# A change to a kernel

A Trainium2 kernel in raw Bass. Each change is traced through the code before it is run; then its result is given, and at the end why.

## The inputs

From the reference program:

~~~python
kernel_name = 'mk_cond_seq_d1_seqx_r4_5a38b0'
_drawn_inputs = setup_inputs
def setup_inputs(seed: int=0):
    np.random.seed(seed)
    _w = jnp.asarray
    def _rec_inputs():
        import jax
        import jax.numpy as jnp
        _rk = jax.random.key(seed)
        x = -0.0003929 + 0.9999 * jax.random.normal(jax.random.fold_in(_rk, 1), (16, 256, 256), jnp.float32)
        _lenS = 256 - jax.random.randint(jax.random.fold_in(_rk, 7), (16,), 0, max(1, 256 // 4) + 1, jnp.int32)
        _lenS2 = 256 - jax.random.randint(jax.random.fold_in(_rk, 8), (16,), 0, max(1, 256 // 4) + 1, jnp.int32)
        cond_256 = -0.0209273 + 1.04763 * jax.random.normal(jax.random.fold_in(_rk, 11), (16, 64), jnp.float32)
        return (x, cond_256)
    x, cond_256 = _rec_inputs()
    def _L0_cond_setup():
        import jax, jax.numpy as jnp
        import numpy as np
        EPS = 1e-06
        def act_quant(x):
            scale = 127.0 / jnp.clip(jnp.max(jnp.abs(x), axis=-1, keepdims=True), 1e-05, None)
            return jnp.clip(jnp.round(x * scale), -128.0, 127.0) / scale
        def weight_quant(w):
            scale = 1.0 / jnp.clip(jnp.mean(jnp.abs(w)), 1e-05, None)
            return jnp.clip(jnp.round(w * scale), -1.0, 1.0) / scale
        key = jax.random.key(seed)
        k0, k1, k2, k3, k4 = jax.random.split(key, 5)
        B, S, D, FF, C = (4, 1024, 256, 1024, 64)
        return {'x': jax.random.normal(k0, (B, S, D), jnp.float32), 'cond': jax.random.normal(k1, (B, C), jnp.float32), 'norm_w': jax.random.normal(k2, (D, C), jnp.float32) * 0.02, 'up_w': jax.random.normal(k3, (2 * FF, D), jnp.float32) * 0.02, 'down_w': jax.random.normal(k4, (D, FF), jnp.float32) * 0.02}
    _L0_cond_all = _L0_cond_setup()
    _L0_cond_in = {k: v for k, v in _L0_cond_all.items() if k in ('norm_w', 'up_w', 'down_w')}
    del _L0_cond_all
    return {'x': x, 'cond_256': cond_256, 'L0_cond_norm_w': _L0_cond_in['norm_w'], 'L0_cond_up_w': _L0_cond_in['up_w'], 'L0_cond_down_w': _L0_cond_in['down_w']}
def setup_inputs(seed=0):
    import zlib
    import numpy as np
    out = dict(_drawn_inputs(seed))
    spreads = {}
    factors = {'cond_256': 8.0, 'L0_cond_norm_w': 8.0}
    for name, (base, spread) in spreads.items():
        noise = np.random.default_rng([zlib.crc32(name.encode()), seed]).standard_normal(out[name].shape)
        drawn = base * np.exp(spread * noise) if base else spread * noise
        out[name] = jnp.asarray(drawn.astype(out[name].dtype))
    for name, factor in factors.items():
        out[name] = (out[name] * factor).astype(out[name].dtype)
    return out
~~~

## The kernel

This version passes the check below.

~~~python
from contextlib import ExitStack
import concourse.bass as bass
from concourse import mybir
P = 128
F32 = mybir.dt.float32
F32R = mybir.dt.float32r
BF16 = mybir.dt.bfloat16
FP16 = mybir.dt.float16
I32 = mybir.dt.int32
ALU = mybir.AluOpType
ACT = mybir.ActivationFunctionType
AX = mybir.AxisListType
EPS = 1e-6
CLIP = 1e-5
QMAX = 127.0
ROUND = 1.5 * 2.0 ** 23
FP16_BIAS = 1536.0
ROUND_FP16 = ROUND + 0x6600
WARM_UP = 9
RSQRT_SEED = float(0x5F3759DF)
RSQRT_STEPS = 3
def gated_ffn(nc, x_rows, x_cols, cond_norm_t, up_t, down_t, out_rows):
    bodies, _, K, body_tokens = x_cols.shape
    batches, _, per_batch, D = x_rows.shape
    C = cond_norm_t.shape[0]
    UP_BLOCKS, BLOCK = up_t.shape[1], up_t.shape[3]
    HALVES = UP_BLOCKS // 2
    FF = HALVES * BLOCK
    FCH = FF // P
    TILES = body_tokens // P
    ROWS = TILES // per_batch
    TOK = per_batch * P
    assert K * P == D and FCH * P == FF and bodies * ROWS == batches
    with ExitStack() as ctx:
        def sb(name, shape, dt):
            return ctx.enter_context(nc.sbuf_tensor(name, shape, dt))
        def psum(name, shape, dt):
            return ctx.enter_context(nc.psum_tensor(name, shape, dt))
        def sem(name):
            return ctx.enter_context(nc.semaphore(name))
        x_sb = sb("x_sb", [P, batches, per_batch, D], F32)
        xt_sb = sb("xt_sb", [P, bodies, K, body_tokens], F32)
        up_sb = sb("up_sb", [P, UP_BLOCKS, K, BLOCK], F32)
        down_sb = sb("down_sb", [P, FCH, D], F32)
        cond_norm_sb = sb("cond_norm_sb", [C, batches + D], F32)
        cond_sb = cond_norm_sb[:, 0:batches]
        norm_sb = cond_norm_sb[:, batches:batches + D].rearrange("c (k p) -> c k p", k=K)
        up_hi = sb("up_hi", [P, UP_BLOCKS, K, BLOCK], F32R)
        up_lo = sb("up_lo", [P, UP_BLOCKS, K, BLOCK], F32R)
        xs_hi = sb("xs_hi", [P, ROWS, K, TOK], F32R)
        xs_lo = sb("xs_lo", [P, ROWS, K, TOK], F32R)
        down_round = sb("down_round", [P, FCH, D], F32)
        down_abs = sb("down_abs", [P, FCH, D], F32)
        down_q = sb("down_q", [P, FCH, D], BF16)
        h_q = sb("h_q", [P, 2, FCH, P], BF16)
        gelu = sb("gelu", [P, HALVES, BLOCK], F32)
        h = sb("h", [P, 2, FF + 1], F32)
        h_round = sb("h_round", [P, 2, FF], F32)
        h_int = sb("h_int", [P, 2, FF], BF16)
        scale_sb = sb("scale_sb", [P, K, batches], F32)
        ones = sb("ones", [P, P], F32)
        round_bias = sb("round_bias", [P, 1], F32)
        last_round_bias = sb("last_round_bias", [P, 1], F32)
        ident = sb("ident", [P, P], FP16)
        warm = sb("warm", [P, BLOCK], BF16)
        square = sb("square", [P, TILES, D], F32)
        sumsq = sb("sumsq", [P, TILES], F32)
        ms = sb("ms", [P, TILES], F32)
        rs = sb("rs", [P, TILES], F32)
        rs_quant = sb("rs_quant", [P, TILES], F32)
        rs_next = sb("rs_next", [P, TILES], F32)
        newton = sb("newton", [P, TILES], F32)
        absmax = sb("absmax", [P, 1], F32)
        rowmax = sb("rowmax", [P, 2], F32)
        inverse = sb("inverse", [P, 1], F32)
        quant = sb("quant", [P, 2], F32)
        dequant = sb("dequant", [P, 2], F32)
        down_sum = sb("down_sum", [P, 1], F32)
        down_mean = sb("down_mean", [P, 1], F32)
        down_scale = sb("down_scale", [P, 1], F32)
        down_factor = sb("down_factor", [P, 1], F32)
        gate_ps = [psum(f"gate_ps{c}", [P, BLOCK], F32) for c in range(HALVES)]
        val_ps = [psum(f"val_ps{c}", [P, BLOCK], F32) for c in range(HALVES)]
        last_turn_ps = [ps[:, :].bitcast(FP16) for ps in gate_ps]
        setup_ps = psum("setup_ps", [P, 512], F32)
        y_ps = [psum(f"y_ps{n}", [P, 512], F32) for n in range(2)]
        cond_loaded = sem("cond_loaded")
        up_loaded = [[sem(f"up_loaded{n}{k}") for k in range(K)] for n in range(UP_BLOCKS)]
        down_loaded = sem("down_loaded")
        xt_first_loaded = sem("xt_first_loaded")
        x_first_loaded = sem("x_first_loaded")
        xt_loaded = sem("xt_loaded")
        x_loaded = sem("x_loaded")
        stored = sem("stored")
        sp_passed = sem("sp_passed")
        pool_passed = sem("pool_passed")
        ones_ready = sem("ones_ready")
        bias_ready = sem("bias_ready")
        warm_ready = sem("warm_ready")
        ident_zero = sem("ident_zero")
        ident_ready = sem("ident_ready")
        scale_ps_ready = sem("scale_ps_ready")
        scale_ready = sem("scale_ready")
        up_hi_ready = sem("up_hi_ready")
        up_lo_ready = sem("up_lo_ready")
        down_sum_ready = sem("down_sum_ready")
        down_sum_ps_ready = sem("down_sum_ps_ready")
        down_step = sem("down_step")
        down_scale_ready = sem("down_scale_ready")
        down_round_ready = sem("down_round_ready")
        down_clip_ready = sem("down_clip_ready")
        down_q_ready = sem("down_q_ready")
        sumsq_ready = sem("sumsq_ready")
        newton_step = sem("newton_step")
        ms_ready = sem("ms_ready")
        rs_ready = sem("rs_ready")
        xs_hi_ready = sem("xs_hi_ready")
        xs_ready = sem("xs_ready")
        gate_ready = sem("gate_ready")
        val_ready = sem("val_ready")
        gelu_ready = sem("gelu_ready")
        h_ready = sem("h_ready")
        absmax_ready = sem("absmax_ready")
        rowmax_ready = sem("rowmax_ready")
        inverse_ready = sem("inverse_ready")
        quant_ready = sem("quant_ready")
        dequant_ready = sem("dequant_ready")
        round_ready = sem("round_ready")
        h_int_ready = sem("h_int_ready")
        turned = [sem(f"turned{n}") for n in range(2)]
        y_ready = sem("y_ready")
        y_done = sem("y_done")
        last_rounded = [sem(f"last_rounded{c}") for c in range(HALVES)]
        last_turned = [sem(f"last_turned{c}") for c in range(HALVES)]
        last_h_q_ready = [sem(f"last_h_q_ready{c}") for c in range(HALVES)]
        block = ctx.enter_context(nc.Block())
        def wait_alone(engine, semaphore, value, passed):
            engine.wait_ge(semaphore, value)
            engine.sem_inc(passed, 1)
        def of_slot(i, j):
            return i * (TILES // 2) + j // 2
        def before(i, j):
            return (i, j - 1) if j >= 1 else (i - 1, j - 1 + TILES)
        def two_before(i, j):
            return before(*before(i, j))
        @block.sync
        def _(sp):
            def load_body(i):
                sp.wait_ge(xt_loaded, 16 * i)
                sp.wait_ge(x_loaded, 16 * i)
                sp.dma_start(x_sb[:, bass.ds(i * ROWS, ROWS), :, :],
                             x_rows[bass.ds(i * ROWS, ROWS)].rearrange("b p j d -> p b j d"))\
                    .then_inc(x_loaded, 16)
                sp.dma_start(xt_sb[:, bass.ds(i, 1), :, :].rearrange("p o k t -> p (o k t)"),
                             x_cols[bass.ds(i, 1)].rearrange("o p k t -> p (o k t)"))\
                    .then_inc(xt_loaded, 16)
            def store_row(b):
                sp.wait_ge(y_done, (b + 1) * per_batch)
                sp.dma_start(out_rows[bass.ds(b, 1)].rearrange("o p j d -> (o p) (j d)"),
                             x_sb[:, bass.ds(b, 1), :, :].rearrange("p o j d -> p (o j d)")).then_inc(stored, 16)
            def turn(t, slot, reused):
                if reused:
                    wait_alone(sp, y_ready, t - 1, sp_passed)
                wait_alone(sp, h_int_ready, t + 1, sp_passed)
                sp.dma_start_transpose(h_q[:, slot, :, :], h_int[:, slot, :]).then_inc(turned[slot], 16)
            def body(i, first, load, last):
                for j in range(TILES):
                    if not (last and j == TILES - 1):
                        turn(i * TILES + j, j % 2, not (first and j < 2))
                    if j % per_batch == 1 and not (first and j == 1):
                        store_row(i * ROWS + j // per_batch - 1)
                    if load and j == 1:
                        load_body(i + 2)
            sp.dma_start(cond_norm_sb[:, :], cond_norm_t).then_inc(cond_loaded, 16)
            sp.dma_start(xt_sb[:, 0, :, 0:TOK], x_cols[0, :, :, 0:TOK]).then_inc(xt_first_loaded, 16)
            sp.dma_start(x_sb[:, 0, :, :], x_rows[0]).then_inc(x_first_loaded, 16)
            for n in range(UP_BLOCKS):
                for k in range(K):
                    sp.dma_start(up_sb[:, n, k, :], up_t[:, n, k, :]).then_inc(up_loaded[n][k], 16)
            sp.dma_start(down_sb[:, :, :], down_t).then_inc(down_loaded, 16)
            sp.dma_start(xt_sb[:, 0, :, TOK:body_tokens], x_cols[0, :, :, TOK:body_tokens]).then_inc(xt_loaded, 16)
            sp.dma_start(x_sb[:, 1, :, :], x_rows[1]).then_inc(x_loaded, 16)
            load_body(1)
            body(0, True, True, False)
            with sp.Fori(1, bodies - 2) as i:
                body(i, False, True, False)
            body(bodies - 2, False, False, False)
            body(bodies - 1, False, False, True)
            for j in range(per_batch):
                sp.wait_ge(y_done, (batches - 1) * per_batch + j + 1)
                sp.dma_start(out_rows[batches - 1, :, j, :], x_sb[:, batches - 1, j, :]).then_inc(stored, 16)
            sp.wait_ge(stored, 16 * (batches - 1 + per_batch))
        @block.gpsimd
        def _(pool):
            def rsqrt(chain, tiles):
                v, y, w = ms[:, tiles], rs_next[:, tiles], newton[:, tiles]
                steps = 1 + 4 * RSQRT_STEPS
                nc.gpsimd.tensor_scalar(v, sumsq[:, tiles], 1.0 / D, EPS, ALU.mult, ALU.add).then_inc(ms_ready, 1)
                pool_wait(ms_ready, chain + 1)
                nc.gpsimd.tensor_scalar(y.bitcast(I32), v.bitcast(I32), -0.5, RSQRT_SEED, ALU.mult, ALU.add)\
                    .then_inc(newton_step, 1)
                for n in range(RSQRT_STEPS):
                    at = chain * steps + 4 * n
                    pool_wait(newton_step, at + 1)
                    nc.gpsimd.tensor_tensor(w, y, y, ALU.mult).then_inc(newton_step, 1)
                    pool_wait(newton_step, at + 2)
                    nc.gpsimd.tensor_tensor(w, w, v, ALU.mult).then_inc(newton_step, 1)
                    pool_wait(newton_step, at + 3)
                    nc.gpsimd.tensor_scalar(w, w, -0.5, 1.5, ALU.mult, ALU.add).then_inc(newton_step, 1)
                    pool_wait(newton_step, at + 4)
                    nc.gpsimd.tensor_tensor(y, w, y, ALU.mult).then_inc(newton_step, 1)
                pool_wait(newton_step, (chain + 1) * steps)
            def use_rs(tiles):
                nc.gpsimd.tensor_scalar(rs_quant[:, tiles], rs_next[:, tiles], QMAX, None, ALU.mult)\
                    .then_inc(rs_ready, 1)
                nc.gpsimd.tensor_copy(rs[:, tiles], rs_next[:, tiles]).then_inc(rs_ready, 1)
            def pool_wait(semaphore, value):
                wait_alone(pool, semaphore, value, pool_passed)
            nc.gpsimd.memset(round_bias[:, :], ROUND).then_inc(bias_ready, 1)
            nc.gpsimd.memset(last_round_bias[:, :], ROUND_FP16).then_inc(bias_ready, 1)
            nc.gpsimd.memset(warm[:, :], 0.0).then_inc(warm_ready, 1)
            nc.gpsimd.memset(ones[:, :], 1.0).then_inc(ones_ready, 1)
            nc.gpsimd.memset(ident[:, :], 0.0).then_inc(ident_zero, 1)
            pool.wait_ge(ident_zero, 1)
            nc.gpsimd.affine_select(out=ident[:, :], in_=ident[:, :], compare_op=ALU.not_equal, fill=1.0,
                                    base=0, pattern=[[-1, P]], channel_multiplier=1).then_inc(ident_ready, 1)
            early, late = slice(0, TILES // 2), slice(TILES // 2, TILES)
            pool.wait_ge(sumsq_ready, TILES // 2)
            rsqrt(0, early)
            use_rs(early)
            pool.wait_ge(down_loaded, 16)
            pool.wait_ge(down_scale_ready, 1)
            nc.gpsimd.tensor_scalar(down_round[:, :, :], down_sb[:, :, :], down_scale[:, :], ROUND,
                                    ALU.mult, ALU.add).then_inc(down_round_ready, 1)
            pool.wait_ge(sumsq_ready, TILES)
            rsqrt(1, late)
            use_rs(late)
            with pool.Fori(1, bodies) as i:
                pool_wait(sumsq_ready, (i + 1) * TILES)
                rsqrt(i + 1, slice(0, TILES))
                pool_wait(quant_ready, i * TILES - TILES // 2)
                use_rs(early)
                pool_wait(quant_ready, i * TILES)
                use_rs(late)
        @block.tensor
        def _(pe):
            def parts(b_slot, j):
                tokens = slice((j % per_batch) * P, (j % per_batch + 1) * P)
                for k in range(K):
                    yield k, xs_hi[:, b_slot, k, tokens], up_hi
                    yield k, xs_hi[:, b_slot, k, tokens], up_lo
                    yield k, xs_lo[:, b_slot, k, tokens], up_hi
            def up_product(out, j, n, done, wait_parts):
                every = list(parts(j // per_batch, j))
                for m, (k, x_part, up_part) in enumerate(every):
                    if wait_parts and m % (len(every) // K) == 0:
                        pe.wait_ge(up_lo_ready, n * K + k + 1)
                    mm = nc.tensor.matmul(out[:, :], x_part, up_part[:, n, k, :],
                                          start=(m == 0), stop=(m == len(every) - 1))
                mm.then_inc(done, 1)
            def gate_half(i, j, c, first):
                t = i * TILES + j
                if not (first and j == 0):
                    pe.wait_ge(gelu_ready, HALVES * (t - 1) + c + 1)
                up_product(gate_ps[c], j, 2 * c, gate_ready, first and j == 0)
            def val_half(i, j, c, first):
                t = i * TILES + j
                if not (first and j == 0):
                    pe.wait_ge(h_ready, HALVES * (t - 1) + c + 1)
                up_product(val_ps[c], j, 2 * c + 1, val_ready, first and j == 0)
            def down_product(i, j, reused):
                t, slot = i * TILES + j, j % 2
                pe.wait_ge(turned[slot], 16 * (of_slot(i, j) + 1))
                if reused:
                    pe.wait_ge(y_done, t - 1)
                for n in range(FCH):
                    mm = nc.tensor.matmul(y_ps[slot][:, 0:D], h_q[:, slot, n, :], down_q[:, n, :],
                                          start=(n == 0), stop=(n == FCH - 1))
                mm.then_inc(y_ready, 1)
            def body(i, first):
                for j in range(TILES):
                    t = i * TILES + j
                    if j % per_batch == 0:
                        pe.wait_ge(xs_ready, i * ROWS + j // per_batch + 1)
                    gate_half(i, j, 0, first)
                    val_half(i, j, 0, first)
                    if first and j == 1:
                        pe.wait_ge(ones_ready, 1)
                        pe.wait_ge(down_sum_ready, 1)
                        nc.tensor.matmul(setup_ps[:, 0:1], ones[:, :], down_sum[:, :], start=True, stop=True)\
                            .then_inc(down_sum_ps_ready, 1)
                    gate_half(i, j, 1, first)
                    if not (first and j < 2):
                        if first and j == 2:
                            pe.wait_ge(down_q_ready, 1)
                        down_product(*two_before(i, j), not (first and j < 4))
                    val_half(i, j, 1, first)
            pe.wait_ge(cond_loaded, 16)
            for k in range(K):
                mm = nc.tensor.matmul(setup_ps[:, k * batches:(k + 1) * batches], norm_sb[:, k, :], cond_sb,
                                      start=True, stop=True)
            mm.then_inc(scale_ps_ready, 1)
            pe.wait_ge(warm_ready, 1)
            for n in range(WARM_UP):
                nc.tensor.matmul(y_ps[0][:, :], warm[:, 0:P], warm[:, :], start=True, stop=True)
            body(0, True)
            with pe.Fori(1, bodies) as i:
                body(i, False)
            down_product(bodies - 1, TILES - 2, True)
            pe.wait_ge(ident_ready, 1)
            slot = (TILES - 1) % 2
            low = h_round[:, slot, :].bitcast(FP16).rearrange("p (f two) -> p f two", two=2)[:, :, 0]
            half = FCH // HALVES
            for c in range(HALVES):
                pe.wait_ge(last_rounded[c], 1)
                for n in range(half):
                    f = c * half + n
                    mm = nc.tensor.transpose(last_turn_ps[c][:, n * P:(n + 1) * P], low[:, f * P:(f + 1) * P],
                                             ident[:, :])
                mm.then_inc(last_turned[c], 1)
            pe.wait_ge(y_done, bodies * TILES - 2)
            for c in range(HALVES):
                pe.wait_ge(last_h_q_ready[c], 1)
                for n in range(half):
                    f = c * half + n
                    mm = nc.tensor.matmul(y_ps[slot][:, 0:D], h_q[:, slot, f, :], down_q[:, f, :],
                                          start=(f == 0), stop=(f == FCH - 1))
            mm.then_inc(y_ready, 1)
        @block.scalar
        def _(act):
            def sum_of_squares(i, j):
                row = x_sb[:, bass.ds(i * ROWS + j // per_batch, 1), j % per_batch, :]\
                    .rearrange("p o d -> p (o d)")
                nc.scalar.activation(square[:, j, :], row, ACT.Square,
                                     accum_out=sumsq[:, j:j + 1]).then_inc(sumsq_ready, 1)
            def gelu_half(i, j, c, first):
                t = i * TILES + j
                act.wait_ge(gate_ready, HALVES * t + c + 1)
                if c == 0 and j in (0, TILES // 2):
                    act.wait_ge(rs_ready, 4 * i + (2 if j == 0 else 4))
                if not (first and j == 0):
                    act.wait_ge(h_ready, HALVES * (t - 1) + c + 1)
                nc.scalar.activation(gelu[:, c, :], gate_ps[c][:, :], ACT.Gelu,
                                     scale=rs[:, j:j + 1]).then_inc(gelu_ready, 1)
            def round_rows(t, slot, reused):
                act.wait_ge(quant_ready, t + 1)
                if reused:
                    act.wait_ge(h_int_ready, t - 1)
                nc.scalar.activation(h_round[:, slot, :], h[:, slot, 0:FF], ACT.Identity,
                                     scale=quant[:, slot:slot + 1], bias=round_bias[:, :])\
                    .then_inc(round_ready, 1)
            def body(i, first, last):
                for j in range(TILES):
                    t = i * TILES + j
                    if j == 2 and not last:
                        act.wait_ge(x_loaded, 16 * (i + 2))
                        act.wait_ge(ms_ready, i + 2)
                    gelu_half(i, j, 0, first)
                    if not (first and j == 0):
                        round_rows(t - 1, (j - 1) % 2, not (first and j < 3))
                    if j == 2 and not last:
                        for n in range(TILES):
                            sum_of_squares(i + 1, n)
                    if first and j == 1:
                        act.wait_ge(x_loaded, 16)
                        for n in range(TILES // 2, TILES):
                            sum_of_squares(i, n)
                    gelu_half(i, j, 1, first)
                    if first and j == 0:
                        act.wait_ge(down_loaded, 16)
                        nc.scalar.activation(down_abs[:, :, :], down_sb[:, :, :], ACT.Abs,
                                             accum_out=down_sum[:, :]).then_inc(down_sum_ready, 1)
                    if first and j == 1:
                        act.wait_ge(down_clip_ready, 1)
                        nc.scalar.activation(down_q[:, :, :], down_round[:, :, :], ACT.Copy, bias=-ROUND)\
                            .then_inc(down_q_ready, 1)
            act.wait_ge(bias_ready, 1)
            nc.scalar.activation(gelu[:, 0, 0:1], round_bias[:, :], ACT.Gelu)
            act.wait_ge(x_first_loaded, 16)
            for j in range(TILES // 2):
                sum_of_squares(0, j)
            for n in range(UP_BLOCKS):
                for k in range(K):
                    act.wait_ge(up_loaded[n][k], 16)
                    nc.scalar.activation(up_hi[:, n, k, :], up_sb[:, n, k, :], ACT.Copy).then_inc(up_hi_ready, 1)
            body(0, True, False)
            with act.Fori(1, bodies - 1) as i:
                body(i, False, False)
            body(bodies - 1, False, True)
            last = bodies * TILES - 1
            slot = last % 2
            act.wait_ge(quant_ready, last + 1)
            act.wait_ge(h_int_ready, last - 1)
            nc.scalar.activation(h_round[:, slot, 0:BLOCK], h[:, slot, 0:BLOCK], ACT.Identity,
                                 scale=quant[:, slot:slot + 1], bias=last_round_bias[:, :])\
                .then_inc(last_rounded[0], 1)
            act.wait_ge(last_turned[0], 1)
            act.wait_ge(y_ready, last - 1)
            nc.scalar.activation(h_q[:, slot, 0:FCH // HALVES, :].rearrange("p n t -> p (n t)"),
                                 last_turn_ps[0][:, 0:BLOCK], ACT.Copy, bias=-FP16_BIAS)\
                .then_inc(last_h_q_ready[0], 1)
        @block.vector
        def _(dve):
            def scaled_parts(i, row, reused):
                b = i * ROWS + row
                if reused:
                    dve.wait_ge(xt_loaded, 16 * (i + 1))
                if reused:
                    dve.wait_ge(val_ready, (b - ROWS + 1) * per_batch * HALVES)
                tokens = slice(row * TOK, (row + 1) * TOK)
                for k in range(K):
                    xt = xt_sb[:, bass.ds(i, 1), k, tokens].rearrange("p o t -> p (o t)")
                    nc.vector.tensor_scalar(xs_hi[:, row, k, :], xt, scale_sb[:, k, bass.ds(b, 1)], None, ALU.mult)\
                        .then_inc(xs_hi_ready, 1)
                for k in range(K):
                    xt = xt_sb[:, bass.ds(i, 1), k, tokens].rearrange("p o t -> p (o t)")
                    dve.wait_ge(xs_hi_ready, b * K + k + 1)
                    ins = nc.vector.scalar_tensor_tensor(xs_lo[:, row, k, :], xt, scale_sb[:, k, bass.ds(b, 1)],
                                                         xs_hi[:, row, k, :].bitcast(F32), ALU.mult, ALU.subtract)
                ins.then_inc(xs_ready, 1)
            def h_half(i, j, c, first):
                t = i * TILES + j
                slot = j % 2
                columns = slice(c * BLOCK, (c + 1) * BLOCK)
                dve.wait_ge(val_ready, HALVES * t + c + 1)
                dve.wait_ge(gelu_ready, HALVES * t + c + 1)
                if c == 0 and not (first and j < 2):
                    dve.wait_ge(round_ready, t - 1)
                nc.vector.tensor_tensor(h[:, slot, columns], val_ps[c][:, :], gelu[:, c, :], ALU.mult)\
                    .then_inc(h_ready, 1)
                dve.wait_ge(h_ready, HALVES * t + c + 1)
                if c == 0:
                    nc.vector.tensor_reduce(h[:, slot, FF:FF + 1], h[:, slot, columns], AX.X, ALU.max,
                                            apply_absolute_value=True).then_inc(absmax_ready, 1)
                else:
                    dve.wait_ge(absmax_ready, HALVES * t + 1)
                    nc.vector.tensor_reduce(absmax[:, :], h[:, slot, BLOCK:FF + 1], AX.X, ALU.max,
                                            apply_absolute_value=True).then_inc(absmax_ready, 1)
            def row_factors(i, j):
                t = i * TILES + j
                slot = j % 2
                dve.wait_ge(absmax_ready, HALVES * (t + 1))
                nc.vector.tensor_scalar(rowmax[:, slot:slot + 1], absmax[:, :], rs[:, j:j + 1], CLIP, ALU.mult, ALU.max)\
                    .then_inc(rowmax_ready, 1)
                if j in (0, TILES // 2):
                    dve.wait_ge(rs_ready, 4 * i + (2 if j == 0 else 4))
                dve.wait_ge(rowmax_ready, t + 1)
                nc.vector.reciprocal(inverse[:, :], rowmax[:, slot:slot + 1]).then_inc(inverse_ready, 1)
                dve.wait_ge(inverse_ready, t + 1)
                nc.vector.tensor_tensor(quant[:, slot:slot + 1], rs_quant[:, j:j + 1], inverse[:, :], ALU.mult)\
                    .then_inc(quant_ready, 1)
            def row_results(t, slot):
                nc.vector.tensor_scalar(dequant[:, slot:slot + 1], rowmax[:, slot:slot + 1], down_factor[:, :],
                                        None, ALU.mult).then_inc(dequant_ready, 1)
            def integers(i, j, reused):
                t, slot = i * TILES + j, j % 2
                dve.wait_ge(round_ready, t + 1)
                if reused:
                    dve.wait_ge(turned[slot], 16 * of_slot(i, j))
                nc.vector.tensor_scalar(h_int[:, slot, :], h_round[:, slot, :], -ROUND, None, ALU.add)\
                    .then_inc(h_int_ready, 1)
            def result(i, j):
                t = i * TILES + j
                row = x_sb[:, bass.ds(i * ROWS + j // per_batch, 1), j % per_batch, :]\
                    .rearrange("p o d -> p (o d)")
                dve.wait_ge(y_ready, t + 1)
                dve.wait_ge(dequant_ready, t + 1)
                nc.vector.scalar_tensor_tensor(row, y_ps[j % 2][:, 0:D], dequant[:, j % 2:j % 2 + 1], row,
                                               ALU.mult, ALU.add).then_inc(y_done, 1)
            def body(i, first, last):
                for j in range(TILES):
                    t = i * TILES + j
                    h_half(i, j, 0, first)
                    if not (first and j == 0):
                        integers(*before(i, j), not (first and j < 3))
                        row_results(t - 1, (j - 1) % 2)
                    if first and j == 1:
                        dve.wait_ge(down_round_ready, 1)
                        nc.vector.tensor_scalar(down_round[:, :, :], down_round[:, :, :], ROUND + 1.0, ROUND - 1.0,
                                                ALU.min, ALU.max).then_inc(down_clip_ready, 1)
                    if j == 0 and not first:
                        scaled_parts(i, 1, True)
                    if j == per_batch and not last:
                        scaled_parts(i + 1, 0, True)
                    h_half(i, j, 1, first)
                    row_factors(i, j)
                    if last and j == TILES - 1:
                        slot = j % 2
                        dve.wait_ge(quant_ready, bodies * TILES)
                        dve.wait_ge(h_int_ready, bodies * TILES - 2)
                        nc.vector.tensor_scalar(h_round[:, slot, BLOCK:FF], h[:, slot, BLOCK:FF],
                                                quant[:, slot:slot + 1], ROUND_FP16, ALU.mult, ALU.add)\
                            .then_inc(last_rounded[1], 1)
                    if first and j == 0:
                        down_weights_scale()
                        dve.wait_ge(xt_loaded, 16)
                        scaled_parts(i, 1, False)
                    if not (first and j < 2):
                        result(*two_before(i, j))
            def down_weights_scale():
                dve.wait_ge(down_sum_ps_ready, 1)
                nc.vector.tensor_scalar(down_mean[:, :], setup_ps[:, 0:1], 1.0 / (FF * D), CLIP, ALU.mult, ALU.max)\
                    .then_inc(down_step, 1)
                dve.wait_ge(down_step, 1)
                nc.vector.reciprocal(down_scale[:, :], down_mean[:, :]).then_inc(down_scale_ready, 1)
                nc.vector.tensor_scalar(down_factor[:, :], down_mean[:, :], 1.0 / QMAX, None, ALU.mult)\
                    .then_inc(down_step, 1)
                dve.wait_ge(down_step, 2)
            dve.wait_ge(scale_ps_ready, 1)
            nc.vector.tensor_scalar(scale_sb[:, :, :].rearrange("p k b -> p (k b)"), setup_ps[:, 0:K * batches],
                                    1.0, None, ALU.add).then_inc(scale_ready, 1)
            dve.wait_ge(scale_ready, 1)
            dve.wait_ge(xt_first_loaded, 16)
            scaled_parts(0, 0, False)
            for n in range(UP_BLOCKS):
                for k in range(K):
                    dve.wait_ge(up_hi_ready, n * K + k + 1)
                    nc.vector.tensor_tensor(up_lo[:, n, k, :], up_sb[:, n, k, :], up_hi[:, n, k, :].bitcast(F32),
                                            ALU.subtract).then_inc(up_lo_ready, 1)
            body(0, True, False)
            with dve.Fori(1, bodies - 1) as i:
                body(i, False, False)
            body(bodies - 1, False, True)
            last = bodies * TILES - 1
            dve.wait_ge(y_done, last - 1)
            row_results(last, last % 2)
            result(bodies - 1, TILES - 2)
            dve.wait_ge(last_turned[1], 1)
            dve.wait_ge(y_ready, last - 1)
            nc.vector.tensor_scalar(h_q[:, last % 2, FCH // HALVES:FCH, :].rearrange("p n t -> p (n t)"),
                                    last_turn_ps[1][:, 0:BLOCK], -FP16_BIAS, None, ALU.add)\
                .then_inc(last_h_q_ready[1], 1)
            result(bodies - 1, TILES - 1)
def kernel(x, cond_256, L0_cond_norm_w, L0_cond_up_w, L0_cond_down_w):
    import numpy as np
    import concourse.bacc as bacc
    from concourse.bass_utils import run_bass_kernel_spmd
    x, cond, norm_w, up_w, down_w = (np.asarray(a) for a in (x, cond_256, L0_cond_norm_w, L0_cond_up_w,
                                                             L0_cond_down_w))
    batches, seq, d = x.shape
    ff = down_w.shape[1]
    per_batch, k, half, body_rows = seq // P, d // P, ff // 2, 2
    x_rows = x.reshape(batches, P, per_batch, d)
    x_cols = x_rows.reshape(batches // body_rows, body_rows, P, per_batch, k, P).transpose(0, 5, 4, 1, 3, 2)
    x_cols = x_cols.reshape(batches // body_rows, P, k, body_rows * seq)
    up_t = up_w.reshape(2, 2, half, k, P)[::-1].transpose(4, 1, 0, 3, 2).reshape(P, 4, k, half)
    down_t = down_w.reshape(d, ff // P, P).transpose(2, 1, 0)
    cond_norm_t = np.concatenate([cond.T, norm_w.T], axis=1)
    arrays = {"x_rows": x_rows, "x_cols": x_cols, "cond_norm_t": cond_norm_t, "up_t": up_t, "down_t": down_t}
    arrays = {name: np.ascontiguousarray(a) for name, a in arrays.items()}
    nc = bacc.Bacc("TRN2", target_bir_lowering=False, num_devices=1)
    args = [nc.dram_tensor(name, a.shape, mybir.dt.from_np(a.dtype), kind="ExternalInput").ap()
            for name, a in arrays.items()]
    out = nc.dram_tensor("y_rows", x_rows.shape, F32, kind="ExternalOutput").ap()
    gated_ffn(nc, *args, out)
    r = run_bass_kernel_spmd(nc, [arrays], core_ids=[0])
    return r.results[0]["y_rows"].reshape(batches, seq, d)
~~~

## The check

Each version is built for the chip and then run in the instruction-level simulator with its race detector on. The run must end, and the outputs must be finite and agree with the reference within bounds. A version can fail by a data race, a semaphore race, a deadlock, NaN or inf, wrong values, a read of memory that it has not written, or a refusal by the build. The simulator fills memory that was never written with NaN and refuses most reads of bytes that still belong to an earlier tile. The race detector takes semaphore waits and drains, with what follows from them, as order. Queue order serves between TensorE's matmuls and transposes, except in the row-tile case below; on another engine it does not order a compute instruction's write after an earlier compute instruction's read, whatever the distance. It also counts as data races, when nothing orders them, two engines on one PSUM bank and 32-partition quadrant, reads included; two matmuls from different row tiles of one tiling mode into one bank and quadrant; and two Pool instructions in which different Q7 cores both read or both write the same 16 partitions, the cores being counted from each operand's start partition. A wait on an engine's compute instruction covers its earlier compute instructions. Most reads of SBUF or PSUM bytes last written under another tensor's name are refused, padding included.

## Change 1, to the kernel above

~~~diff
--- before.py
+++ after.py
@@ -54,7 +54,7 @@
         down_q = sb("down_q", [P, FCH, D], BF16)
         h_q = sb("h_q", [P, 2, FCH, P], BF16)
         gelu = sb("gelu", [P, HALVES, BLOCK], F32)
-        h = sb("h", [P, 2, FF + 1], F32)
+        h = sb("h", [P, 2, FF + 2], F32)
         h_round = sb("h_round", [P, 2, FF], F32)
         h_int = sb("h_int", [P, 2, FF], BF16)
         scale_sb = sb("scale_sb", [P, K, batches], F32)
@@ -79,10 +79,12 @@
         down_mean = sb("down_mean", [P, 1], F32)
         down_scale = sb("down_scale", [P, 1], F32)
         down_factor = sb("down_factor", [P, 1], F32)
+        LAST_PARTS = [slice(0, BLOCK // 2), slice(BLOCK // 2, BLOCK)]
         gate_ps = [psum(f"gate_ps{c}", [P, BLOCK], F32) for c in range(HALVES)]
         val_ps = [psum(f"val_ps{c}", [P, BLOCK], F32) for c in range(HALVES)]
         last_turn_ps = [ps[:, :].bitcast(FP16) for ps in gate_ps]
         setup_ps = psum("setup_ps", [P, 512], F32)
+        last_val_ps = [val_ps[HALVES - 1], setup_ps]
         y_ps = [psum(f"y_ps{n}", [P, 512], F32) for n in range(2)]
         cond_loaded = sem("cond_loaded")
         up_loaded = [[sem(f"up_loaded{n}{k}") for k in range(K)] for n in range(UP_BLOCKS)]
@@ -130,6 +132,8 @@
         turned = [sem(f"turned{n}") for n in range(2)]
         y_ready = sem("y_ready")
         y_done = sem("y_done")
+        last_val_ready = sem("last_val_ready")
+        last_h_ready = sem("last_h_ready")
         last_rounded = [sem(f"last_rounded{c}") for c in range(HALVES)]
         last_turned = [sem(f"last_turned{c}") for c in range(HALVES)]
         last_h_q_ready = [sem(f"last_h_q_ready{c}") for c in range(HALVES)]
@@ -250,24 +254,29 @@
                     yield k, xs_hi[:, b_slot, k, tokens], up_hi
                     yield k, xs_hi[:, b_slot, k, tokens], up_lo
                     yield k, xs_lo[:, b_slot, k, tokens], up_hi
-            def up_product(out, j, n, done, wait_parts):
+            def up_product(out, j, n, columns, done, wait_parts):
                 every = list(parts(j // per_batch, j))
                 for m, (k, x_part, up_part) in enumerate(every):
                     if wait_parts and m % (len(every) // K) == 0:
                         pe.wait_ge(up_lo_ready, n * K + k + 1)
-                    mm = nc.tensor.matmul(out[:, :], x_part, up_part[:, n, k, :],
+                    mm = nc.tensor.matmul(out[:, 0:columns.stop - columns.start], x_part, up_part[:, n, k, columns],
                                           start=(m == 0), stop=(m == len(every) - 1))
                 mm.then_inc(done, 1)
             def gate_half(i, j, c, first):
                 t = i * TILES + j
                 if not (first and j == 0):
                     pe.wait_ge(gelu_ready, HALVES * (t - 1) + c + 1)
-                up_product(gate_ps[c], j, 2 * c, gate_ready, first and j == 0)
+                up_product(gate_ps[c], j, 2 * c, slice(0, BLOCK), gate_ready, first and j == 0)
             def val_half(i, j, c, first):
                 t = i * TILES + j
                 if not (first and j == 0):
                     pe.wait_ge(h_ready, HALVES * (t - 1) + c + 1)
-                up_product(val_ps[c], j, 2 * c + 1, val_ready, first and j == 0)
+                up_product(val_ps[c], j, 2 * c + 1, slice(0, BLOCK), val_ready, first and j == 0)
+            def last_val_half():
+                c = HALVES - 1
+                pe.wait_ge(h_ready, HALVES * (bodies * TILES - 1))
+                for out, part in zip(last_val_ps, LAST_PARTS):
+                    up_product(out, TILES - 1, 2 * c + 1, part, last_val_ready, False)
             def down_product(i, j, reused):
                 t, slot = i * TILES + j, j % 2
                 pe.wait_ge(turned[slot], 16 * (of_slot(i, j) + 1))
@@ -277,9 +286,8 @@
                     mm = nc.tensor.matmul(y_ps[slot][:, 0:D], h_q[:, slot, n, :], down_q[:, n, :],
                                           start=(n == 0), stop=(n == FCH - 1))
                 mm.then_inc(y_ready, 1)
-            def body(i, first):
+            def body(i, first, last):
                 for j in range(TILES):
-                    t = i * TILES + j
                     if j % per_batch == 0:
                         pe.wait_ge(xs_ready, i * ROWS + j // per_batch + 1)
                     gate_half(i, j, 0, first)
@@ -290,11 +298,16 @@
                         nc.tensor.matmul(setup_ps[:, 0:1], ones[:, :], down_sum[:, :], start=True, stop=True)\
                             .then_inc(down_sum_ps_ready, 1)
                     gate_half(i, j, 1, first)
-                    if not (first and j < 2):
-                        if first and j == 2:
+                    if not first:
+                        down_product(*two_before(i, j), True)
+                    if last and j == TILES - 1:
+                        last_val_half()
+                    else:
+                        val_half(i, j, 1, first)
+                    if first and j >= 2:
+                        if j == 2:
                             pe.wait_ge(down_q_ready, 1)
-                        down_product(*two_before(i, j), not (first and j < 4))
-                    val_half(i, j, 1, first)
+                        down_product(0, j - 2, False)
             pe.wait_ge(cond_loaded, 16)
             for k in range(K):
                 mm = nc.tensor.matmul(setup_ps[:, k * batches:(k + 1) * batches], norm_sb[:, k, :], cond_sb,
@@ -303,15 +316,16 @@
             pe.wait_ge(warm_ready, 1)
             for n in range(WARM_UP):
                 nc.tensor.matmul(y_ps[0][:, :], warm[:, 0:P], warm[:, :], start=True, stop=True)
-            body(0, True)
-            with pe.Fori(1, bodies) as i:
-                body(i, False)
+            body(0, True, False)
+            with pe.Fori(1, bodies - 1) as i:
+                body(i, False, False)
+            body(bodies - 1, False, True)
             down_product(bodies - 1, TILES - 2, True)
             pe.wait_ge(ident_ready, 1)
             slot = (TILES - 1) % 2
             low = h_round[:, slot, :].bitcast(FP16).rearrange("p (f two) -> p f two", two=2)[:, :, 0]
             half = FCH // HALVES
-            for c in range(HALVES):
+            for c in (1, 0):
                 pe.wait_ge(last_rounded[c], 1)
                 for n in range(half):
                     f = c * half + n
@@ -319,12 +333,12 @@
                                              ident[:, :])
                 mm.then_inc(last_turned[c], 1)
             pe.wait_ge(y_done, bodies * TILES - 2)
-            for c in range(HALVES):
+            for c in (1, 0):
                 pe.wait_ge(last_h_q_ready[c], 1)
                 for n in range(half):
                     f = c * half + n
                     mm = nc.tensor.matmul(y_ps[slot][:, 0:D], h_q[:, slot, f, :], down_q[:, f, :],
-                                          start=(f == 0), stop=(f == FCH - 1))
+                                          start=(f == half), stop=(f == half - 1))
             mm.then_inc(y_ready, 1)
         @block.scalar
         def _(act):
@@ -436,6 +450,24 @@
                     dve.wait_ge(absmax_ready, HALVES * t + 1)
                     nc.vector.tensor_reduce(absmax[:, :], h[:, slot, BLOCK:FF + 1], AX.X, ALU.max,
                                             apply_absolute_value=True).then_inc(absmax_ready, 1)
+            def last_h_half():
+                slot = (TILES - 1) % 2
+                t = bodies * TILES - 1
+                dve.wait_ge(gelu_ready, HALVES * (t + 1))
+                for n, part in enumerate(LAST_PARTS):
+                    columns = slice(BLOCK + part.start, BLOCK + part.stop)
+                    dve.wait_ge(last_val_ready, n + 1)
+                    nc.vector.tensor_tensor(h[:, slot, columns], last_val_ps[n][:, 0:part.stop - part.start],
+                                            gelu[:, 1, part], ALU.mult)\
+                        .then_inc(last_h_ready, 1)
+                    dve.wait_ge(last_h_ready, 2 * n + 1)
+                    if n == 0:
+                        nc.vector.tensor_reduce(h[:, slot, FF + 1:FF + 2], h[:, slot, columns], AX.X, ALU.max,
+                                                apply_absolute_value=True).then_inc(last_h_ready, 1)
+                    else:
+                        dve.wait_ge(absmax_ready, HALVES * t + 1)
+                        nc.vector.tensor_reduce(absmax[:, :], h[:, slot, columns.start:FF + 2], AX.X, ALU.max,
+                                                apply_absolute_value=True).then_inc(absmax_ready, 1)
             def row_factors(i, j):
                 t = i * TILES + j
                 slot = j % 2
@@ -482,7 +514,10 @@
                         scaled_parts(i, 1, True)
                     if j == per_batch and not last:
                         scaled_parts(i + 1, 0, True)
-                    h_half(i, j, 1, first)
+                    if last and j == TILES - 1:
+                        last_h_half()
+                    else:
+                        h_half(i, j, 1, first)
                     row_factors(i, j)
                     if last and j == TILES - 1:
                         slot = j % 2
@@ -524,12 +559,12 @@
             last = bodies * TILES - 1
             dve.wait_ge(y_done, last - 1)
             row_results(last, last % 2)
-            result(bodies - 1, TILES - 2)
             dve.wait_ge(last_turned[1], 1)
             dve.wait_ge(y_ready, last - 1)
             nc.vector.tensor_scalar(h_q[:, last % 2, FCH // HALVES:FCH, :].rearrange("p n t -> p (n t)"),
                                     last_turn_ps[1][:, 0:BLOCK], -FP16_BIAS, None, ALU.add)\
                 .then_inc(last_h_q_ready[1], 1)
+            result(bodies - 1, TILES - 2)
             result(bodies - 1, TILES - 1)
 def kernel(x, cond_256, L0_cond_norm_w, L0_cond_up_w, L0_cond_down_w):
     import numpy as np
~~~

### Trace

1. The sizes are D=256, K=2, FF=1024, BLOCK=512, HALVES=2, FCH=8, TILES=4, per_batch=2, ROWS=2, bodies=8, so tiles run t=0..31. The diff by hunk:
 - `h` grows to FF+2 columns.
 - `LAST_PARTS` = 0:256 and 256:512; `last_val_ps` = val_ps[1] and setup_ps.
 - New semaphores `last_val_ready`, `last_h_ready`.
 - `up_product` takes a column slice; `last_val_half` is added on the tensor queue.
 - `body` on the tensor queue: the down product of the first body moves after `val_half`; the last body is peeled.
 - The tail transposes and last products run c=1 first; start is f==4, stop is f==3.
 - `last_h_half` on Vector replaces `h_half(7,3,1)`.
 - The Vector tail writes `h_q` before `result(7,2)`.

2. Space. `h` gains 8 bytes per partition, from 8200 to 8208. The large tensors sum to about 187,000 bytes, against roughly 208 KiB usable. PSUM stays at 2+2+1+2 = 7 banks of 8. Semaphores number about 62 of the 256 on the core, of which some are reserved. Every other use of `h` slices 0:FF, BLOCK:FF or FF:FF+1, so the wider row stride moves nothing logically.

3. `up_product` in ordinary tiles. `slice(0, BLOCK)` gives `out[:, 0:512]` and `up_part[:, n, k, 0:512]`, the same operands as before. In the last half, n=2*1+1=3 is the same weight block that `val_half` with c=1 used. The output is `out[:, 0:256]`, the moving operand columns 0:256 then 256:512. Each group has 6 matmuls, start on m=0 and stop on m=5, each group in its own bank, so neither start flag can clear the other's bits.

4. Does the write to setup_ps collide with old readers? Vector reads it for `scale_sb` and `down_mean`, both in or before body 0. The tensor queue waits `h_ready` >= 2*31=62 before the write, which completes on Vector long after those reads. For val_ps[1], the last reader is `h_half(7,2,1)`, t=30, whose increment is number 62. Both banks are free.

5. Is val_ps[1] read while setup_ps is written? Yes, possibly, but in different banks. The Trainium skill's PSUM page puts the hazard at one bank and quadrant, so the pair is legal. `last_val_ready` reaches 1 after the first group and 2 after the second; Vector waits `n + 1`, and reads only columns 0:256 of each, all of them written.

6. Counts that lose increments. `val_ready` now ends at 63. Its largest waiters: `h_half(7,3,0)` needs 2*31+1=63, met by the c=0 half; `scaled_parts(7,1)` needs (15-2+1)*4=56. `h_ready` also ends at 63; the last gelu wants 61 and 62, and `last_val_half` wants 62. Nothing asks for 64 on either.

7. `last_h_half`, n=0: columns 512:768 of slot 1. The gelu wait is 64, the final count. Old readers of slot 1: rounding of t=29 is covered by `round_ready` >= 30 in `h_half(7,3,0)`; Vector's own t=29 reduce by its `absmax_ready` waits. The product raises `last_h_ready` to 1, the wait is 2*0+1=1, and the reduce writes column 1025 and raises it to 2.

8. n=1: columns 768:1024, product raises 3, the wait is 2*1+1=3. All increments come from one engine in sequence, so 3 includes the reduce. The final reduce reads 768:1026: products 768:1024, column 1024 from c=0 (wait `absmax_ready` >= 63), column 1025 from n=0. The first part's maximum is therefore folded in, and no column is unwritten. `absmax` was last read by `row_factors` for t=30, which then waited `rowmax_ready` 31. The increment makes `absmax_ready` 64, as `row_factors` for t=31 demands.

9. Rounding of the last tile. ACT waits `quant_ready` 32 and reads h 0:512. Vector waits 32 and reads 512:1024; its products were already awaited through `last_h_ready` 3. The old h_round slot readers are covered on both by `h_int_ready` 30.

10. The moved down product in body 0. At j=2 the queue now runs gate, val, gate, val, then `down_q_ready` and down t=0; at j=3 down t=1. Both first-use y_ps banks after warm-up, which is the same engine. At i=1, j=0 down t=2 waits `y_done` >= 1, i.e. the reader of y_ps[0]; t=3 waits 2. Could the delay close a cycle? `val_half(0,2,1)` needs h of t=1. Vector's `result(0,0)` follows `row_factors(0,2)`, which needs that val half, already ahead of the down product. Sync's turn of t=2 needs `y_ready` 1, from the end of j=2, and its `h_int` 3 arrives in Vector's j=3. Turn t=3 needs `y_ready` 2 and h_int 4; `store_row(0)` needs `y_done` 2 from Vector's j=3, fed by down t=1. All progress forward.

11. The peeled loop. `Fori(1, 7)` plus body 7 covers i=1..7. For i=4, j=0, `two_before` gives (3,2), t=14, wait y_done 13: results 0..12 done, tile 12 being the former user of slot 0. The deleted local `t` in `body` has no remaining use there.

12. Transposes with c=1 first write gate_ps[1]. Was the gelu read finished? `last_rounded[1]` comes from Vector, which passed `gelu_ready` >= 64, so it carries that order. c=0 waits `last_rounded[0]`, raised on ACT after its gelu work. `low` columns 512:1024 are Vector's half, 0:512 are ACT's.

13. Tail order on Vector. `y_done` is 30 after body 7 (results 0..29), so its wait of 30 passes. It then waits `last_turned[1]`, which needs down t=30 (turned[0], y_done 29) and `last_rounded[1]`, all already issued. The `y_ready` >= 30 wait covers the t=29 read of h_q slot 1. Does dropping `result(7,2)` below remove a needed wait? The only one it had ahead of h_q was `y_ready` 31, about slot 0, so h_q slot 1 does not rest on it. The tensor queue asks only `y_done` 30 before y_ps[1], so no cycle.

14. Last accumulation: f=4 starts, 5,6,7,0,1,2, f=3 stops; `h_q` and `down_q` are both indexed by f. The skill's PSUM page has start clear the bank's bits and later matmuls add; the order fits. Meanwhile `result(7,2)` reads y_ps[0], another bank. Stores wait `y_done` 31 and 32 in the same row order.

15. Weighing: no fault was met. The riskiest access is the reuse of setup_ps for the second value part and the maximum folded through column 1025; `pe.wait_ge(h_ready, HALVES * (bodies * TILES - 1))` and `dve.wait_ge(last_h_ready, 2 * n + 1)` close them. The forecast is a pass.

Verdict before the run: it passes the check (chance of passing: 92 in 100).

### Result

The version passed the check.

## Why change 1 passed

A near version failed with a data race:

~~~text
PsumBankConflict: PSUM bank conflict (core 0): DVE READ(val_ps1) and the earlier PE WRITE(val_ps1) both use PSUM bank 3, partitions 0-31, and nothing orders them: the earlier instruction is PE instruction #1026 and engine DVE is only synchronized with PE instructions through #1020.
Prior Instruction I-973 :  PE Matmult out=[dt.float32@val_ps1_set+256:[[512, 128], [1, 256]]] in=[dt.float32r@up_hi_set+3840:[[4096, 128], [1, 256]], dt.float32r@xs_lo_set+896:[[1024, 128], [1, 128]]] start_tensor_calc=False stop_tensor_calc=True tile_size=(128, 128) tile_position=(0, 0)  update:S[last_val_ready]++1
[cut]
~~~

From that version to this one:

~~~diff
--- before.py
+++ after.py
@@ -85,4 +85,5 @@
         last_turn_ps = [ps[:, :].bitcast(FP16) for ps in gate_ps]
         setup_ps = psum("setup_ps", [P, 512], F32)
+        last_val_ps = [val_ps[HALVES - 1], setup_ps]
         y_ps = [psum(f"y_ps{n}", [P, 512], F32) for n in range(2)]
         cond_loaded = sem("cond_loaded")
@@ -259,5 +260,5 @@
                     if wait_parts and m % (len(every) // K) == 0:
                         pe.wait_ge(up_lo_ready, n * K + k + 1)
-                    mm = nc.tensor.matmul(out[:, columns], x_part, up_part[:, n, k, columns],
+                    mm = nc.tensor.matmul(out[:, 0:columns.stop - columns.start], x_part, up_part[:, n, k, columns],
                                           start=(m == 0), stop=(m == len(every) - 1))
                 mm.then_inc(done, 1)
@@ -275,6 +276,6 @@
                 c = HALVES - 1
                 pe.wait_ge(h_ready, HALVES * (bodies * TILES - 1))
-                for part in LAST_PARTS:
-                    up_product(val_ps[c], TILES - 1, 2 * c + 1, part, last_val_ready, False)
+                for out, part in zip(last_val_ps, LAST_PARTS):
+                    up_product(out, TILES - 1, 2 * c + 1, part, last_val_ready, False)
             def down_product(i, j, reused):
                 t, slot = i * TILES + j, j % 2
@@ -457,5 +458,6 @@
                     columns = slice(BLOCK + part.start, BLOCK + part.stop)
                     dve.wait_ge(last_val_ready, n + 1)
-                    nc.vector.tensor_tensor(h[:, slot, columns], val_ps[1][:, part], gelu[:, 1, part], ALU.mult)\
+                    nc.vector.tensor_tensor(h[:, slot, columns], last_val_ps[n][:, 0:part.stop - part.start],
+                                            gelu[:, 1, part], ALU.mult)\
                         .then_inc(last_h_ready, 1)
                     dve.wait_ge(last_h_ready, 2 * n + 1)
~~~

The riskiest place is the split of the last value half. While Vector multiplies the first 256 columns, TensorE already runs the second group of six matmuls. `dve.wait_ge(last_val_ready, n + 1)` at n=0 covers the first group only, so the two engines overlap by design.

What keeps this legal is `last_val_ps = [val_ps[HALVES - 1], setup_ps]`: the groups write different banks. In the near version both wrote `val_ps[c]` at disjoint columns. Its message says Vector's read of `val_ps1` and the write by PE instruction #1026 both use bank 3, and that Vector is synchronized only through #1020. Six instructions separate the numbers, one whole group. The named matmul writes `val_ps1_set+256` and updates `last_val_ready`, so it ends the second group; the read is likely the n=0 product, since its line is cut.

The deciding rule is in the message and in the Trainium skill's PSUM page: two engines conflict by bank and 32-partition quadrant, even at disjoint columns.

Taking `setup_ps` is safe because its readers finish in or before body 0, and TensorE first passes `pe.wait_ge(h_ready, HALVES * (bodies * TILES - 1))`, a value of 62, raised by later Vector work. Both groups write from column 0, and Vector reads the same 0:256.

On a chip. No chip run of this version is shown, and a pass in the simulator leaves that open.

The trace in hindsight. The forecast was right. Step 5 decided it: the overlap was found and closed by the separate banks, with step 4 showing `setup_ps` free.

Step 13 is false where it says "The only one it had ahead of h_q was `y_ready` 31". `result(7,2)` also holds `dve.wait_ge(dequant_ready, t + 1)`, which is 31 at t=30. The conclusion stands: that count concerns `dequant`, not `h_q`, and `result` still makes the wait before its own read.

Step 2 is also false where it says "Every other use of `h` slices 0:FF, BLOCK:FF or FF:FF+1". `h_half` also uses columns 0:BLOCK and reduces `h[:, slot, BLOCK:FF + 1]`, and the last rounding on ACT reads `h[:, slot, 0:BLOCK]`. None of these reaches column 1025, so the conclusion of that step stands.

The run settles the doubts about reuse of `setup_ps`, the order of the tail, the first body's moved down products and the reversed accumulation, in the simulator only.

To carry over. When one PSUM result is split so that Vector can read the first part while TensorE writes the second, check that the parts lie in different banks or quadrants, since disjoint columns do not separate them. For a borrowed bank, also find its last reader and the wait that orders it.
